# Second attention: scores of two heads issued together, with the transposes, value products and output projection moved one trip later on the tensor, vector and scalar engines

A Trainium2 kernel in raw Bass, reviewed for correctness before it was run.

## The reference

~~~python
import numpy as np
import jax
import jax.numpy as jnp
def _softmax(x, axis=-1):
    return jax.nn.softmax(x, axis=axis)
def _gelu(x):
    return jax.nn.gelu(x, approximate=True)
def _silu(x):
    return jax.nn.silu(x)
def _sigmoid(x):
    return jax.nn.sigmoid(x)
def _layernorm(x, axis=-1, eps=1e-05):
    m = jnp.mean(x, axis=axis, keepdims=True)
    v = jnp.var(x, axis=axis, keepdims=True)
    return (x - m) / jnp.sqrt(v + eps)
def _scatter_add(tgt, idx, src, axis=0):
    return tgt.at[idx].add(src)
def _segment_sum(src, seg, n):
    return jax.ops.segment_sum(src, seg, n)
kernel_name = 'mk_perceiver_d1_seqx_r4_82c844'
def setup_inputs(seed: int=0):
    np.random.seed(seed)
    _w = jnp.asarray
    def _rec_inputs():
        import jax
        import jax.numpy as jnp
        _rk = jax.random.key(seed)
        x = 7.22e-05 + 1 * jax.random.normal(jax.random.fold_in(_rk, 1), (1, 256, 512), jnp.float32)
        _lenS = 256 - jax.random.randint(jax.random.fold_in(_rk, 7), (1,), 0, max(1, 256 // 4) + 1, jnp.int32)
        _lenS2 = 4096 - jax.random.randint(jax.random.fold_in(_rk, 8), (1,), 0, max(1, 4096 // 4) + 1, jnp.int32)
        _ctx_2048P = jax.random.normal(jax.random.fold_in(_rk, 11), (1, 16, 512), jnp.float32)
        _ctx_2048c = jax.random.dirichlet(jax.random.fold_in(_rk, 511), 0.3 * jnp.ones((16,), jnp.float32), (1, 4096))
        _ctx_2048t = jnp.einsum('bsk,bkd->bsd', _ctx_2048c, _ctx_2048P)
        _ctx_2048t = _ctx_2048t * jax.lax.rsqrt(jnp.mean(jnp.square(_ctx_2048t)) + 1e-12) * 0.953939
        ctx_2048 = -0.000514642 + 1.00011 * (_ctx_2048t + 0.3 * jax.random.normal(jax.random.fold_in(_rk, 611), (1, 4096, 512), jnp.float32))
        return (x, ctx_2048)
    x, ctx_2048 = _rec_inputs()
    def _L0_xattn_setup():
        import jax, jax.numpy as jnp
        import numpy as np
        D_MODEL = 512
        NUM_HEADS = 16
        HEAD_DIM = D_MODEL // NUM_HEADS
        def _fq_sym(x, axis):
            s = jnp.max(jnp.abs(x), axis=axis, keepdims=True) / 127.0
            s = jnp.maximum(s, 1e-08)
            q = jnp.clip(jnp.round(x / s), -127.0, 127.0) * s
            return x + jax.lax.stop_gradient(q - x)
        def _fq_unsigned(x, axis):
            s = jnp.max(x, axis=axis, keepdims=True) / 255.0
            s = jnp.maximum(s, 1e-08)
            q = jnp.clip(jnp.round(x / s), 0.0, 255.0) * s
            return x + jax.lax.stop_gradient(q - x)
        key = jax.random.key(seed)
        ks = jax.random.split(key, 8)
        B, N, M, C = (2, 512, 128, D_MODEL)
        return {'x': jax.random.normal(ks[0], (B, N, C), jnp.float32), 'cond': jax.random.normal(ks[1], (B, M, C), jnp.float32), 'Wq': jax.random.normal(ks[2], (C, C), jnp.float32) * 0.02, 'bq': jnp.zeros((C,), jnp.float32), 'Wkv': jax.random.normal(ks[3], (C, 2 * C), jnp.float32) * 0.02, 'bkv': jnp.zeros((2 * C,), jnp.float32), 'Wp': jax.random.normal(ks[4], (C, C), jnp.float32) * 0.02, 'bp': jnp.zeros((C,), jnp.float32)}
    _L0_xattn_all = _L0_xattn_setup()
    _L0_xattn_in = {k: v for k, v in _L0_xattn_all.items() if k in ('Wq', 'bq', 'Wkv', 'bkv', 'Wp', 'bp')}
    del _L0_xattn_all
    def _L0_attn_setup():
        import jax, jax.numpy as jnp
        import numpy as np
        D, NH, DH, DC, DCQ, DHR = (512, 16, 128, 128, 384, 64)
        B, L = (2, 512)
        ROPE_THETA = 10000.0
        def _rope(x):
            dim = x.shape[-1]
            seq = x.shape[1]
            inv_freq = 1.0 / ROPE_THETA ** (jnp.arange(0, dim, 2, dtype=jnp.float32) / dim)
            ang = jnp.arange(seq, dtype=jnp.float32)[:, None] * inv_freq[None, :]
            cos = jnp.concatenate([jnp.cos(ang), jnp.cos(ang)], -1)[None, :, None, :]
            sin = jnp.concatenate([jnp.sin(ang), jnp.sin(ang)], -1)[None, :, None, :]
            x1, x2 = (x[..., :dim // 2], x[..., dim // 2:])
            rot = jnp.concatenate([-x2, x1], -1)
            return x * cos + rot * sin
        key = jax.random.key(seed)
        ks = jax.random.split(key, 9)
        w = lambda k, shp: jax.random.normal(k, shp, jnp.float32) * 0.02
        return dict(x=jax.random.normal(ks[0], (B, L, D), jnp.float32), W_D_Q=w(ks[1], (D, DCQ)), W_U_Q=w(ks[2], (DCQ, NH * DH)), W_Q_R=w(ks[3], (DCQ, NH * DHR)), W_D_KV=w(ks[4], (D, DC)), W_U_K=w(ks[5], (DC, NH * DH)), W_K_R=w(ks[6], (D, NH * DHR)), W_U_V=w(ks[7], (DC, NH * DH)), W_O=w(ks[8], (NH * DH, D)))
    _L0_attn_all = _L0_attn_setup()
    _L0_attn_in = {k: v for k, v in _L0_attn_all.items() if k in ('W_D_Q', 'W_U_Q', 'W_Q_R', 'W_D_KV', 'W_U_K', 'W_K_R', 'W_U_V', 'W_O')}
    del _L0_attn_all
    def _L0_ffn_setup():
        import jax, jax.numpy as jnp
        import numpy as np
        ACT_BITS = 8
        EPS = 1e-05
        def act_quant(x, bits=ACT_BITS):
            qb = float(2 ** (bits - 1))
            scale = qb / jnp.clip(jnp.max(jnp.abs(x), axis=-1, keepdims=True), EPS)
            xq = jnp.clip(jnp.round(x * scale), -qb, qb - 1) / scale
            return x + jax.lax.stop_gradient(xq - x)
        def weight_quant(w):
            scale = 1.0 / jnp.clip(jnp.mean(jnp.abs(w)), EPS)
            wq = jnp.clip(jnp.round(w * scale), -1.0, 1.0) / scale
            return w + jax.lax.stop_gradient(wq - w)
        def fwht(x):
            shape = x.shape
            n = shape[-1]
            x = x.reshape(-1, n)
            h = 1
            while h < n:
                x = x.reshape(-1, n // (2 * h), 2, h)
                a, b = (x[..., 0, :], x[..., 1, :])
                x = jnp.stack([a + b, a - b], axis=-2).reshape(-1, n)
                h *= 2
            return (x * (1.0 / np.sqrt(n)).astype(np.float32)).reshape(shape)
        def bitlinear(x, w):
            return jnp.einsum('bsh,oh->bso', act_quant(x), weight_quant(w))
        def h_bitlinear(x, w):
            return jnp.einsum('bsh,oh->bso', act_quant(fwht(x)), weight_quant(w))
        key = jax.random.key(seed)
        k1, k2, k3, k4 = jax.random.split(key, 4)
        H, I = (512, 2048)
        B, S = (4, 512)
        std_in = 1.0 / np.sqrt(H)
        std_mid = 1.0 / np.sqrt(I)
        return {'x': jax.random.normal(k1, (B, S, H), dtype=jnp.float32), 'w_gate': jax.random.normal(k2, (I, H), dtype=jnp.float32) * std_in, 'w_up': jax.random.normal(k3, (I, H), dtype=jnp.float32) * std_in, 'w_down': jax.random.normal(k4, (H, I), dtype=jnp.float32) * std_mid}
    _L0_ffn_all = _L0_ffn_setup()
    _L0_ffn_in = {k: v for k, v in _L0_ffn_all.items() if k in ('w_gate', 'w_up', 'w_down')}
    del _L0_ffn_all
    return {'x': x, 'ctx_2048': ctx_2048, 'L0_xattn_Wq': _L0_xattn_in['Wq'], 'L0_xattn_bq': _L0_xattn_in['bq'], 'L0_xattn_Wkv': _L0_xattn_in['Wkv'], 'L0_xattn_bkv': _L0_xattn_in['bkv'], 'L0_xattn_Wp': _L0_xattn_in['Wp'], 'L0_xattn_bp': _L0_xattn_in['bp'], 'L0_attn_W_D_Q': _L0_attn_in['W_D_Q'], 'L0_attn_W_U_Q': _L0_attn_in['W_U_Q'], 'L0_attn_W_Q_R': _L0_attn_in['W_Q_R'], 'L0_attn_W_D_KV': _L0_attn_in['W_D_KV'], 'L0_attn_W_U_K': _L0_attn_in['W_U_K'], 'L0_attn_W_K_R': _L0_attn_in['W_K_R'], 'L0_attn_W_U_V': _L0_attn_in['W_U_V'], 'L0_attn_W_O': _L0_attn_in['W_O'], 'L0_ffn_w_gate': _L0_ffn_in['w_gate'], 'L0_ffn_w_up': _L0_ffn_in['w_up'], 'L0_ffn_w_down': _L0_ffn_in['w_down']}
def reference(x, ctx_2048, L0_xattn_Wq, L0_xattn_bq, L0_xattn_Wkv, L0_xattn_bkv, L0_xattn_Wp, L0_xattn_bp, L0_attn_W_D_Q, L0_attn_W_U_Q, L0_attn_W_Q_R, L0_attn_W_D_KV, L0_attn_W_U_K, L0_attn_W_K_R, L0_attn_W_U_V, L0_attn_W_O, L0_ffn_w_gate, L0_ffn_w_up, L0_ffn_w_down):
    import jax
    import jax.numpy as jnp
    def _L0_xattn_ref(x, cond, Wq, bq, Wkv, bkv, Wp, bp):
        import jax, jax.numpy as jnp
        import numpy as np
        D_MODEL = 512
        NUM_HEADS = 16
        HEAD_DIM = D_MODEL // NUM_HEADS
        def _fq_sym(x, axis):
            s = jnp.max(jnp.abs(x), axis=axis, keepdims=True) / 127.0
            s = jnp.maximum(s, 1e-08)
            q = jnp.clip(jnp.round(x / s), -127.0, 127.0) * s
            return x + jax.lax.stop_gradient(q - x)
        def _fq_unsigned(x, axis):
            s = jnp.max(x, axis=axis, keepdims=True) / 255.0
            s = jnp.maximum(s, 1e-08)
            q = jnp.clip(jnp.round(x / s), 0.0, 255.0) * s
            return x + jax.lax.stop_gradient(q - x)
        B, N, C = x.shape
        H, hd = (NUM_HEADS, HEAD_DIM)
        q = (x @ Wq + bq).reshape(1, B * N, H, hd)
        kv = (cond @ Wkv + bkv).reshape(1, -1, 2, H, hd)
        k, v = (kv[:, :, 0], kv[:, :, 1])
        scale = 1.0 / np.sqrt(hd).astype(np.float32)
        q = jnp.transpose(q * scale, (0, 2, 1, 3))
        k = jnp.transpose(k, (0, 2, 1, 3))
        v = jnp.transpose(v, (0, 2, 1, 3))
        q = _fq_sym(q, axis=-1)
        k = _fq_sym(k, axis=-1)
        v = _fq_sym(v, axis=2)
        attn = jnp.einsum('bhqd,bhkd->bhqk', q, k)
        attn = jax.nn.softmax(attn.astype(jnp.float32), axis=-1)
        attn = _fq_unsigned(attn, axis=-1)
        out = jnp.einsum('bhqk,bhkd->bhqd', attn, v)
        out = jnp.transpose(out, (0, 2, 1, 3)).reshape(B, N, C)
        return out @ Wp + bp
    def _L0_attn_ref(x, W_D_Q, W_U_Q, W_Q_R, W_D_KV, W_U_K, W_K_R, W_U_V, W_O):
        import jax, jax.numpy as jnp
        import numpy as np
        D, NH, DH, DC, DCQ, DHR = (512, 16, 128, 128, 384, 64)
        B, L = (2, 512)
        ROPE_THETA = 10000.0
        def _rope(x):
            dim = x.shape[-1]
            seq = x.shape[1]
            inv_freq = 1.0 / ROPE_THETA ** (jnp.arange(0, dim, 2, dtype=jnp.float32) / dim)
            ang = jnp.arange(seq, dtype=jnp.float32)[:, None] * inv_freq[None, :]
            cos = jnp.concatenate([jnp.cos(ang), jnp.cos(ang)], -1)[None, :, None, :]
            sin = jnp.concatenate([jnp.sin(ang), jnp.sin(ang)], -1)[None, :, None, :]
            x1, x2 = (x[..., :dim // 2], x[..., dim // 2:])
            rot = jnp.concatenate([-x2, x1], -1)
            return x * cos + rot * sin
        Bq, Lq, _ = x.shape
        qc = x @ W_D_Q
        q_base = (qc @ W_U_Q).reshape(Bq, Lq, NH, DH)
        q_rope = (qc @ W_Q_R).reshape(Bq, Lq, NH, DHR)
        c = x @ W_D_KV
        k_base = (c @ W_U_K).reshape(Bq, Lq, NH, DH)
        k_rope = (x @ W_K_R).reshape(Bq, Lq, NH, DHR)
        v = (c @ W_U_V).reshape(Bq, Lq, NH, DH)
        q_rope = _rope(q_rope)
        k_rope = _rope(k_rope)
        q = jnp.concatenate([q_base, q_rope], -1)
        k = jnp.concatenate([k_base, k_rope], -1)
        scale = DH ** (-0.5)
        scores = jnp.einsum('bqhd,bkhd->bhqk', q, k) * scale
        attn = jax.nn.softmax(scores, axis=-1)
        out = jnp.einsum('bhqk,bkhd->bqhd', attn, v).reshape(Bq, Lq, NH * DH)
        return out @ W_O
    def _L0_ffn_ref(x, w_gate, w_up, w_down):
        import jax, jax.numpy as jnp
        import numpy as np
        ACT_BITS = 8
        EPS = 1e-05
        def act_quant(x, bits=ACT_BITS):
            qb = float(2 ** (bits - 1))
            scale = qb / jnp.clip(jnp.max(jnp.abs(x), axis=-1, keepdims=True), EPS)
            xq = jnp.clip(jnp.round(x * scale), -qb, qb - 1) / scale
            return x + jax.lax.stop_gradient(xq - x)
        def weight_quant(w):
            scale = 1.0 / jnp.clip(jnp.mean(jnp.abs(w)), EPS)
            wq = jnp.clip(jnp.round(w * scale), -1.0, 1.0) / scale
            return w + jax.lax.stop_gradient(wq - w)
        def fwht(x):
            shape = x.shape
            n = shape[-1]
            x = x.reshape(-1, n)
            h = 1
            while h < n:
                x = x.reshape(-1, n // (2 * h), 2, h)
                a, b = (x[..., 0, :], x[..., 1, :])
                x = jnp.stack([a + b, a - b], axis=-2).reshape(-1, n)
                h *= 2
            return (x * (1.0 / np.sqrt(n)).astype(np.float32)).reshape(shape)
        def bitlinear(x, w):
            return jnp.einsum('bsh,oh->bso', act_quant(x), weight_quant(w))
        def h_bitlinear(x, w):
            return jnp.einsum('bsh,oh->bso', act_quant(fwht(x)), weight_quant(w))
        gate = bitlinear(x, w_gate)
        up = bitlinear(x, w_up)
        intermediate = jax.nn.silu(gate) * up
        return h_bitlinear(intermediate, w_down)
    x = x + _L0_xattn_ref(_layernorm(x, axis=-1), ctx_2048, L0_xattn_Wq, L0_xattn_bq, L0_xattn_Wkv, L0_xattn_bkv, L0_xattn_Wp, L0_xattn_bp)
    x = x + _L0_attn_ref(_layernorm(x, axis=-1), L0_attn_W_D_Q, L0_attn_W_U_Q, L0_attn_W_Q_R, L0_attn_W_D_KV, L0_attn_W_U_K, L0_attn_W_K_R, L0_attn_W_U_V, L0_attn_W_O)
    x = x + _L0_ffn_ref(_layernorm(x, axis=-1), L0_ffn_w_gate, L0_ffn_w_up, L0_ffn_w_down)
    return x
_drawn_inputs = setup_inputs
def setup_inputs(seed=0):
    import zlib
    import numpy as np
    out = dict(_drawn_inputs(seed))
    spreads = {'L0_xattn_bq': (0.0, 0.8), 'L0_xattn_bkv': (0.0, 0.1), 'L0_xattn_bp': (0.0, 0.1)}
    factors = {'L0_xattn_Wq': 7.542,
     'L0_attn_W_D_Q': 8.0,
     'L0_attn_W_U_Q': 8.0,
     'L0_attn_W_Q_R': 8.0,
     'L0_attn_W_D_KV': 3.481,
     'L0_attn_W_U_K': 8.0,
     'L0_attn_W_K_R': 8.0,
     'L0_attn_W_U_V': 3.523,
     'L0_attn_W_O': 3.539}
    for name, (base, spread) in spreads.items():
        noise = np.random.default_rng([zlib.crc32(name.encode()), seed]).standard_normal(out[name].shape)
        drawn = base * np.exp(spread * noise) if base else spread * noise
        out[name] = jnp.asarray(drawn.astype(out[name].dtype))
    for name, factor in factors.items():
        out[name] = (out[name] * factor).astype(out[name].dtype)
    return out
~~~

## The kernel before

This version passed the check below.

Parts that the change does not touch are left out, as marked.

~~~python
from contextlib import ExitStack
import math
import numpy as np
import concourse.bass as bass
from concourse import mybir
F32 = mybir.dt.float32
BF16 = mybir.dt.bfloat16
F16 = mybir.dt.float16
I16 = mybir.dt.int16
ALU = mybir.AluOpType
ACT = mybir.ActivationFunctionType
AX = mybir.AxisListType.X
P = 128
D = 512
N = 256
QT = N // P
M = 4096
KC = D // P
H, HD = 16, 32
G = 4
HG = H // G
TOK = 512
STEPS = M // TOK
SLOTS = 2 * HG
UNITS = H * QT
SCW = 1024
NCH = M // SCW
MAGIC = 12582912.0
EPS = 1e-5
F16_TOP = 16384.0
TINY = 1e-30
LN255 = math.log(255.0)
RING = 5
NH, DH, DR = 16, 128, 64
DCQ, DCV = 384, 128
QC = DCQ // P
I = 2048
IB = I // P
def build(nc, x, ctxT, wk, wv, bk, bvT, wq, bq, wp, bp, wdq, wuq, wqr, wdkv, wuk, wkr, wuv, wo,
          wg, wu, wd, ident, identb, rotate, cosT, sinT, had, out):
    with ExitStack() as es:
        sk_dram = nc.dram_tensor("key_scales", [G, P, P], F32).ap()
        ARENA = 208896 // 4
        arena = es.enter_context(nc.sbuf_tensor("arena", [P, ARENA], F32))
# ... lines 45 to 72 left out
        def small(shape, dt=F32, name=[0]):
            name[0] += 1
            return es.enter_context(nc.sbuf_tensor(f"small{name[0]}", [P] + shape, dt))
# ... lines 76 to 104 left out
        EXTENTS = 2 + STEPS
# ... lines 106 to 129 left out
        ps = es.enter_context(nc.psum_tensor("ps", [P, 8, 512], F32))
        def sem(name):
            return es.enter_context(nc.semaphore(name))
# ... lines 133 to 166 left out
        WCH = 2048
# ... lines 168 to 205 left out
        assert o_tail + 65536 <= o_oall
        oT2 = qbT
        y_sb = at(o_tail, [QT, I])
        ti = at(o_tail + 16384, [QT, I], BF16)
        x1 = o_all
        nmax2 = small([2, QT])
        sum2 = small([2, QT])
        wsum = small([12])
        wmean = small([3])
# ... lines 215 to 218 left out
        MEAN_AT = (0, 10)
        BF = 92
# ... lines 221 to 225 left out
        pj, pja, pjd, rp, rpu = (sem(n) for n in ("job_done", "job_by_act", "job_by_dve", "rotated", "rope_done"))
        sc2, nb2, ex2, pn2, pt2, pe2, av2, as2, wo2 = (sem(n) for n in (
            "scores2", "bias2", "exp2", "p2_scaled", "p2_turned", "p2_stored", "av2", "av2_stored", "wo2_done"))
        xrb = sem("bias_in_residual")
# ... lines 230 to 238 left out
        def rope_after(n):
            r = n - (UQ0 - 1)
            return r if 0 <= r < NROPE else None
        def rope_raw(r):
            return JOBS[KR0 + r][0]
# ... lines 244 to 257 left out
        def jobs():
# ... lines 259 to 262 left out
            out = [(qccT[:, 0:2, :], [(lambda k, m=m: mla["dq"][:, k, m * P:(m + 1) * P], x_of, KC) for m in (0, 1)]),
                   (qccT[:, 2:4, :], [(lambda k: mla["dq"][:, k, 2 * P:3 * P], x_of, KC),
                                      (lambda k: mla["dkv"][:, k, :], x_of, KC)])]
            out += pairs(krT, col("kr"), x_of, KC, NH // 2)
            out += pairs(qrT, col("qr"), q_of, QC, NH // 2)
            out += pairs(kbT, lambda k, m: mla["uk"][:, m * P:(m + 1) * P], c_of, 1, NH)
            out += pairs(qbT, col("uq"), q_of, QC, NH)
            for t in range(QT):
                for c in range(4):
# ... lines 272 to 275 left out
        JOBS = jobs()
        NJ = len(JOBS)
        KR0, QR0, UK0, UQ0, V0 = 2, 6, 10, 18, 26
        NROPE = NH // 2
        need_w = {0: ["dq"], 1: ["dkv"], KR0: ["kr"], QR0: ["qr"], UK0: ["uk"], UQ0: ["uq"], V0: ["uv"]}
        block = es.enter_context(nc.Block())
        SLOT_END = UNITS + 3
        ORDER = (2, 3, 0, 1)
        def ctx_extent(j):
            return 1 + j
        E_WV = EXTENTS - 1
        def extent(e):
            if e == 0:
                return wk_stage, wk16
            if e == E_WV:
                return wv_stage, wv16
            tok = slice((e - 1) * TOK, e * TOK)
            return stage[(e - 1) % len(stage)], [part[:, :, tok] for part in ctx16]
        def extent_loaded(e):
            return ld_wkv[0] if e == 0 else ld_wkv[1] if e == E_WV else ld_ctx[e - 1]
        FIRST_V = [(0, j) for j in (4, 5, 6, 7)]
        def value_steps(s):
            if s < 2:
                return [(0, 2 * s), (0, 2 * s + 1)] if s >= 0 else []
            g, j = (s - 2) // STEPS + 1, (s - 2) % STEPS
            return [(g, j)] if g < G else []
        def value_count(g, j):
            return STEPS * g + (j + 1 if g else (j - 4) % STEPS + 1)
        def values_turned_in(s):
            return (s - 2) // SLOTS if s >= 2 and (s - 2) % SLOTS == 0 and (s - 2) // SLOTS < G else None
        def pair_place(m, j, cp):
            b = (j // 4) * 16 + 8 * cp + j % 4
            return m.rearrange("p (h q) -> p q h", h=H)[:, b:b + 5:4, :]
        @block.sync
        def _(sp):
# ... lines 311 to 366 left out
            for k in range(4):
                sp.wait_ge(tern, 3 * (KC if k < 3 else KC + 2))
                sp.dma_start(wd32[k], wd[:, k]).then_inc(ld_d[k], 16)
            for t in range(QT):
# ... lines 371 to 374 left out
        def _(pe):
# ... lines 376 to 379 left out
            def spread_max(e):
# ... lines 381 to 383 left out
                if e:
                    pe.wait_ge(xs, e)
                pe.matmul(ps[:, 6, 0:P], xmax[:, e:e + 1].broadcast_to([P, P]), id32[:, :], start=True,
                          stop=True).then_inc(xr_, 1)
            def turn_latents():
                for t in range(QT):
# ... lines 390 to 400 left out
            def turn_queries(r):
                pe.wait_ge(s_q4, QT)
                if r:
                    pe.wait_ge(s_qTe, r)
                else:
                    pe.wait_ge(ld_const, 32)
                for hh in range(4):
# ... lines 408 to 412 left out
            def project_keys(j, cp):
                if j:
                    pe.wait_ge(kevac, 2 * (j - 1) + cp + 1)
                for c in (2 * cp, 2 * cp + 1):
                    tok = slice(j * TOK + c * P, j * TOK + (c + 1) * P)
                    for k in range(KC):
                        for i, (cpart, wpart) in enumerate(((0, 0), (0, 1), (1, 0))):
                            last = pe.matmul(ps[:, c, :], ctx16[cpart][:, k, tok], wk16[wpart][:, k, :],
                                             start=(k == 0 and i == 0), stop=(k == KC - 1 and i == 2))
                last.then_inc(kproj, 1)
            def turn_keys(j):
                if not 0 <= j < STEPS:
                    return
                if j == 0:
                    pe.wait_ge(ld_const, 32)
                    pe.wait_ge(s_q32, 1)
                else:
                    pe.wait_ge(kbe, 2 * j)
                pe.wait_ge(kxu, 2 * j + 2)
# ... lines 432 to 444 left out
            def project_values(g, j, bank, ks):
                if ks[0] == 0:
                    free(bank)
                tok = slice(j * TOK, (j + 1) * TOK)
                for k in ks:
                    for i, (wpart, cpart) in enumerate(((0, 0), (0, 1), (1, 0))):
                        last = pe.matmul(ps[:, bank, :], wv16[wpart][:, k, g * P:(g + 1) * P], ctx16[cpart][:, k, tok],
                                         start=(k == 0 and i == 0), stop=(k == KC - 1 and i == 2))
                if ks[-1] == KC - 1:
                    last.then_inc(vproj, 1)
                    read[bank] = (vevac, value_count(g, j))
            def turn_values(g, c):
# ... lines 457 to 461 left out
                last.then_inc(vtr, 1)
                read[7] = (vsd, 2 * g + c + 1) if c < 2 else (vsa, 2 * g + c - 1)
            def scores(u, k):
                h, t = u // QT, u % QT
# ... lines 466 to 470 left out
                if n >= 2:
                    pe.wait_ge(scu, n - 1)
                else:
                    pe.wait_ge(vevac, 2 * n + 2)
                for a in range(2):
                    row = slice(HD * (2 * cp + a), HD * (2 * cp + a + 1))
                    last = pe.matmul(ps[:, 2 * (n % 2) + a, :], qT4[row, h, t * P:(t + 1) * P],
                                     kT[row, h, 4 * r:4 * r + 4, :].rearrange("p a b -> p (a b)"),
                                     start=True, stop=True)
                last.then_inc(scs, 1)
            def turn_p(u, q):
                if q == 0:
                    pe.wait_ge(ex, u + 1)
                bank = 4 + q % 2
                if u == 0 and q < 2:
                    pe.wait_ge(kbe, 2 * STEPS)
                free(bank)
# ... lines 488 to 490 left out
                last.then_inc(tp, 1)
                read[bank] = (tact, 2 * u + q + 1) if q < 2 else (tdve, 2 * u + q - 1)
            def values(u, q):
                h = u // QT
# ... lines 495 to 497 left out
                if u % SLOTS == 0:
                    pe.wait_ge(*((vsd if q < 2 else vsa), 2 * (g + 1)))
                pe.wait_ge(*((tact, 2 * u + q + 1) if q < 2 else (tdve, 2 * u + q - 1)))
                for b in range(8 * q, 8 * q + 8):
                    tile = 16 * (b // 16) + 4 * (b % 4) + b // 4 % 4
# ... lines 503 to 531 left out
            for s in range(UNITS + 2):
# ... lines 533 to 536 left out
                turned = values_turned_in(s)
                inline = steps if turned is None and s >= 2 else []
                if now:
                    scores(s, 0)
# ... lines 541 to 597 left out
                for k in range(KC):
                    last = pe.transpose(ps[:, 4 + t, k * P:(k + 1) * P], xn2[:, t, k * P:(k + 1) * P], id32[:, :])
                last.then_inc(s_xnT, 1)
            pe.wait_ge(s_xnTe, 2 * QT)
            pe.wait_ge(ld_rope, 48)
            for n, (dst, products) in enumerate(JOBS):
                for name in need_w.get(n, []):
                    pe.wait_ge(ld_a[name], 16)
                if n == QR0:
                    pe.wait_ge(pja, 1)
                    pe.wait_ge(pjd, 1)
                if n >= 6:
                    pe.wait_ge(pjd if n % 2 else pja, (n - 6) // 2 + 1)
                width = 512 // len(products)
                for b, (lhs, rhs, kc) in enumerate(products):
                    for k in range(kc):
                        last = pe.matmul(ps[:, n % 6, b * width:(b + 1) * width], lhs(k), rhs(k),
                                         start=(k == 0), stop=(k == kc - 1))
                last.then_inc(pj, 1)
                r = rope_after(n)
                if r is not None:
                    pe.wait_ge(pjd if r % 2 else pja, (KR0 + r) // 2 + 1)
                    if r >= 2:
                        pe.wait_ge(rpu, r - 1)
                    for b in range(2):
                        last = pe.matmul(ps[:, 6 + r % 2, b * N:(b + 1) * N], rot_sb, rope_raw(r)[:, b, :],
                                         start=True, stop=True)
                    last.then_inc(rp, 1)
            pe.wait_ge(pja, NJ // 2)
            pe.wait_ge(pjd, NJ // 2)
            def scores2(h):
                if h == 0:
                    pe.wait_ge(rpu, NROPE)
                if h >= 2:
                    pe.wait_ge(ex2, h - 1)
                a = DR * (h % 2)
                for t in range(QT):
                    o = ps[:, h % 2, t * N:(t + 1) * N]
                    q = slice(t * P, (t + 1) * P)
                    pe.matmul(o, qbT[:, h, q], kbT[:, h, :], start=True, stop=False)
                    last = pe.matmul(o, qrT[a:a + DR, h // 2, q], krT[a:a + DR, h // 2, :], start=False, stop=True)
                last.then_inc(sc2, 1)
            def turn2(h):
                pe.wait_ge(pn2, h + 1)
                if h >= 2:
                    pe.wait_ge(pe2, h - 1)
                for kt in range(QT):
                    for t in range(QT):
                        last = pe.transpose(ps[:, 2 + h % 2, kt * N + t * P:kt * N + (t + 1) * P],
                                            e2[:, h % 2, t, kt * P:(kt + 1) * P], id32[:, :])
                last.then_inc(pt2, 1)
            def values2(h):
                pe.wait_ge(pe2, h + 1)
                if h >= 2:
                    pe.wait_ge(as2, h - 1)
                for kt in range(QT):
                    last = pe.matmul(ps[:, 4 + h % 2, 0:N], v2[:, kt, h * DH:(h + 1) * DH], pT2[:, h % 2, kt, :],
                                     start=(kt == 0), stop=(kt == QT - 1))
                if h in MEAN_AT:
                    a = MEAN_AT.index(h)
                    pe.wait_ge(wgs, 4 * (a + 1))
                    pe.wait_ge(ones_s, 1)
                    last = pe.matmul(ps[:, 4 + h % 2, N:N + 4], ones, wsum[:, 4 * a:4 * a + 4], start=True, stop=True)
                last.then_inc(av2, 1)
            def project2(h):
                pe.wait_ge(as2, h + 1)
                if h == 0:
                    pe.wait_ge(ld_wo, 16)
                for t in range(QT):
                    pe.matmul(ps[:, 6 + t, :], oT2[:, h, t * P:(t + 1) * P], wo_sb[:, h, :],
                              start=(h == 0), stop=(h == NH - 1)).then_inc(wo2, 1)
            for i in range(NH + 3):
                if i < NH:
                    scores2(i)
                if 0 <= i - 1 < NH:
                    turn2(i - 1)
                if 0 <= i - 2 < NH:
                    values2(i - 2)
                if i == NH + 2:
                    pe.wait_ge(wgs, 12)
                    pe.matmul(ps[:, 4, N:N + 4], ones, wsum[:, 8:12], start=True, stop=True).then_inc(wdm, 1)
                if 0 <= i - 3 < NH:
                    project2(i - 3)
            pe.wait_ge(ld_const, 48)
            for t in range(QT):
                pe.wait_ge(xis, t + 1)
                for k in range(KC):
                    last = pe.transpose(ps[:, 4 + t, :].bitcast(BF16)[:, k * P:(k + 1) * P],
                                        xi[:, t, k * P:(k + 1) * P], idb[:, :])
                last.then_inc(xit, 1)
            pe.wait_ge(tern, 24)
            pe.wait_ge(xie, QT)
            for n in range(QT * 4):
                t, c = n // 4, n % 4
                if n >= 4:
                    pe.wait_ge(gd, n - 3)
                for b, w in ((0, wgb), (1, wub)):
                    for k in range(KC):
                        last = pe.matmul(ps[:, 4 * b + n % 4, :], xiT[:, k, t * P:(t + 1) * P],
                                         w[k][:, c * 512:(c + 1) * 512], start=(k == 0), stop=(k == KC - 1))
                last.then_inc(gp, 1)
            def hadamard(n):
                pe.wait_ge(ue, n + 1)
                if n >= 2:
                    pe.wait_ge(ye, n - 1)
                else:
                    pe.wait_ge(gd, 7 + n)
                for b in range(4):
                    last = pe.matmul(ps[:, 6 + n % 2, b * P:(b + 1) * P], uT[:, n % 2, b, :], had_sb,
                                     start=True, stop=True)
                last.then_inc(hp, 1)
            def down(t):
                if t == 0:
                    pe.wait_ge(wdr, 4)
                for b in range(IB):
                    if b % 8 == 0:
# ... lines 714 to 726 left out
            for t in range(QT):
                pe.wait_ge(fw, t + 1)
                pe.wait_ge(fwp, t + 1)
                for n in range(4 * t, 4 * t + 4):
                    if n >= 2:
                        pe.wait_ge(ue, n - 1)
                    else:
                        pe.wait_ge(gd, 5 + n)
                    for b in range(4):
# ... lines 736 to 745 left out
        def _(dve):
            linked = [0]
            def link(ins):
                linked[0] += 1
                ins.then_inc(chain, 1)
                dve.wait_ge(chain, linked[0])
            def round_to(dst, src, mark):
                dve.tensor_scalar(dst, src, MAGIC, -MAGIC, ALU.add, ALU.add).then_inc(mark, 1)
            def variance(src, make=None):
                for t in range(QT):
                    if make:
                        link(make(t))
                    link(dve.bn_stats(stats[:, t, :], src[:, t, :]))
                    ins = dve.bn_aggr(mv[:, t, :], stats[:, t, :])
                link(ins)
                dve.tensor_scalar(rstd[:, :], mv[:, :, 1], EPS, None, ALU.add).then_inc(s_var, 1)
            def normalize(src, dst, n):
# ... lines 763 to 770 left out
            def round_queries():
                dve.wait_ge(s_qs, 1)
                heads = q32.rearrange("p t (h d) -> p (t h) d", h=H)
                link(dve.tensor_reduce(qmax[:, :], heads, AX, ALU.max, apply_absolute_value=True))
                link(dve.tensor_scalar(sq[:, :], qmax[:, :], 1.0 / 127.0, 1e-8, ALU.mult, ALU.max))
                link(dve.reciprocal(qinv[:, :], sq[:, :]))
# ... lines 777 to 790 left out
            def split_inverse(e):
                if e >= EXTENTS:
                    return
                dve.wait_ge(xst, 2 * e + 2)
                ins = dve.reciprocal(xscale[:, e:e + 1], xunit[:, e:e + 1])
                if e == E_WV:
                    ins = dve.tensor_scalar(unscale_v[:, :], xunit[:, 1:1 + STEPS], xunit[:, e:e + 1], None, ALU.mult)
                elif e:
                    ins = dve.tensor_scalar(unscale_k[:, e - 1:e], xunit[:, e:e + 1], xunit[:, 0:1], None, ALU.mult)
                ins.then_inc(xs, 1)
            def low_part(e):
                if e >= EXTENTS:
# ... lines 803 to 806 left out
            def key_evacuate(j, cp):
                if not 0 <= j < STEPS:
                    return
                dve.wait_ge(kproj, 2 * j + cp + 1)
                if j == 0 and cp == 0:
                    dve.wait_ge(ld_bk, 16)
                dve.scalar_tensor_tensor(k32[:, cp], ps[:, 2 * cp:2 * cp + 2, :], unscale_k[:, j:j + 1],
                                         bk_sb.unsqueeze(1).broadcast_to([P, 2, D]), ALU.mult, ALU.add).then_inc(kevac, 1)
            def key_max(j, cp):
# ... lines 816 to 818 left out
                dve.tensor_reduce(pair_place(skall, j, cp), k32[:, cp].rearrange("p a (h d) -> p a h d", d=HD), AX,
                                  ALU.max, apply_absolute_value=True).then_inc(kmax, 1)
            def key_scale(j, cp):
                if not 0 <= j < STEPS:
# ... lines 823 to 842 left out
            def max_values(g, j):
                n = value_count(g, j)
                dve.wait_ge(vevac, n)
                dve.tensor_reduce(vmax[:, j:j + 1], v32[:, j * TOK:(j + 1) * TOK], AX, ALU.max,
                                  apply_absolute_value=True).then_inc(vabs, 1)
                if n == STEPS * (g + 1):
                    dve.wait_ge(vabs, STEPS * (g + 1))
# ... lines 850 to 860 left out
            def store_values(g, c):
                dve.wait_ge(vtr, NCH * g + c + 1)
                if g and c == 0:
                    dve.wait_ge(pv, NCH * SLOTS * g)
                dve.tensor_copy(vI[:, 8 * c:8 * c + 8, :].rearrange("p a b -> p (a b)"),
                                ps[:, 7, :].bitcast(I16)).then_inc(vsd, 1)
            def scale_scores(u, k):
# ... lines 868 to 870 left out
                dve.wait_ge(scs, n + 1)
                if u < 2 and k == 0:
                    dve.wait_ge(s_qT, 4)
                    dve.wait_ge(skt, 1)
# ... lines 875 to 938 left out
            for s in range(SLOT_END):
# ... lines 940 to 973 left out
                if now:
                    exp_bias(s)
                if late and s % 2 == 0:
                    out_scale((s - 2) // 2)
                if s == UNITS + 1:
# ... lines 979 to 994 left out
            for n in range(NJ):
                dst, products = JOBS[n]
                if n % 2:
                    dve.wait_ge(pj, n + 1)
                    if len(products) == 2:
                        dve.tensor_copy(dst, ps[:, n % 6, :].rearrange("p (a b) -> p a b", a=2)).then_inc(pjd, 1)
                    else:
                        dve.tensor_copy(dst, ps[:, n % 6, :]).then_inc(pjd, 1)
                if n == UQ0 - 1:
                    dve.wait_ge(ld_rope, 48)
                if rope_after(n) is not None:
                    rope(rope_after(n))
            def ternary(i):
                c, step = i // 3, i % 3
                a, k = c // KC, c % KC
                w = (wg32, wu32)[a][:, k, :]
                if i:
                    dve.wait_ge(tern, i)
                if i % 12 == 0:
                    dve.wait_ge(wgs, 4 * (a + 1))
                if step == 0:
                    dve.tensor_scalar(w, w, winv[:, a:a + 1], MAGIC, ALU.mult, ALU.add).then_inc(tern, 1)
                elif step == 1:
                    dve.tensor_scalar(w, w, MAGIC + 1.0, MAGIC - 1.0, ALU.min, ALU.max).then_inc(tern, 1)
                else:
                    dve.tensor_scalar((wgb, wub)[a][k], w, -MAGIC, None, ALU.add).then_inc(tern, 1)
            def mean_of(a, total):
                link(dve.tensor_scalar(wmean[:, a:a + 1], total, 1.0 / (I * D), EPS, ALU.mult, ALU.max))
                link(dve.reciprocal(winv[:, a:a + 1], wmean[:, a:a + 1]))
            def tern_at(i):
                return i - 3 if 3 <= i < 9 else i - 7 if 13 <= i < 19 else None
            def clip_down(k):
                dve.wait_ge(wdch, k + 1)
                dve.tensor_scalar(wd32[k], wd32[k], MAGIC + 1.0, MAGIC - 1.0, ALU.min, ALU.max).then_inc(wdclip, 1)
            for i in range(NH + 3):
                h = i - 1
                if 0 <= h < NH:
                    dve.wait_ge(ex2, h + 1)
                    link(dve.reciprocal(sum2[:, h % 2, :], sum2[:, h % 2, :]))
                    for t in range(QT):
                        ins = dve.tensor_scalar(e2[:, h % 2, t, :], e2[:, h % 2, t, :], sum2[:, h % 2, t:t + 1],
                                                None, ALU.mult)
                    ins.then_inc(pn2, 1)
                if i < NH:
                    dve.wait_ge(sc2, i + 1)
                    if i >= 2:
                        dve.wait_ge(ex2, i - 1)
                    link(dve.tensor_reduce(nmax2[:, i % 2, :], ps[:, i % 2, :].rearrange("p (t k) -> p t k", t=QT),
                                           AX, ALU.max))
                    dve.tensor_scalar(nmax2[:, i % 2, :], nmax2[:, i % 2, :], -DH ** -0.5, None,
                                      ALU.mult).then_inc(nb2, 1)
                if tern_at(i) is not None:
                    ternary(2 * tern_at(i))
                h = i - 2
                if 0 <= h < NH:
                    dve.wait_ge(av2, h + 1)
                    if h in MEAN_AT:
                        a = MEAN_AT.index(h)
                        link(dve.tensor_reduce(wmean[:, a:a + 1], ps[:, 4 + h % 2, N:N + 4], AX, ALU.add))
                        mean_of(a, wmean[:, a:a + 1])
                    dve.tensor_copy(oT2[:, h, :], ps[:, 4 + h % 2, 0:N]).then_inc(as2, 1)
                if tern_at(i) is not None:
                    ternary(2 * tern_at(i) + 1)
            def scales_of(c):
                link(dve.tensor_scalar(amax[:, c], amax[:, c], EPS, 1.0 / 128.0, ALU.max, ALU.mult))
                link(dve.reciprocal(ascale[:, c], amax[:, c]))
            def to_units(src, t):
                return dve.tensor_scalar(src, src, ascale[:, t:t + 1], MAGIC, ALU.mult, ALU.add)
            def clip(dst, src):
                return dve.tensor_scalar(dst, src, MAGIC + 127.0, -MAGIC, ALU.min, ALU.add)
            def residual2(t):
                dve.wait_ge(wo2, QT * (NH - 1) + t + 1)
                return dve.tensor_tensor(x1[:, t, :], x1[:, t, :], ps[:, 6 + t, :], ALU.add)
            dve.wait_ge(wdm, 1)
            link(dve.tensor_reduce(wmean[:, 2:3], ps[:, 4, N:N + 4], AX, ALU.add))
            mean_of(2, wmean[:, 2:3])
            dve.sem_inc(wdsc, 1)
            layernorm(x1, xn3, 2, residual2)
            dve.wait_ge(s_xn, 3 * QT)
            for t in range(QT):
                ins = dve.tensor_reduce(amax[:, t:t + 1], xn3[:, t, :], AX, ALU.max, apply_absolute_value=True)
            link(ins)
            scales_of(slice(0, QT))
            for t in range(QT):
                ins = to_units(xn3[:, t, :], t)
            link(ins)
            for t in range(QT):
                clip(xi[:, t, :], xn3[:, t, :]).then_inc(xis, 1)
            for a in range(2):
                ins = dve.tensor_scalar(deq[:, a, :], amax[:, :], wmean[:, a:a + 1], None, ALU.mult)
            link(ins)
            dve.sem_inc(wum, 1)
            for k in range(4):
# ... lines 1088 to 1093 left out
            for t in range(QT):
                for c in range(4):
                    gated(4 * t + c)
                dve.wait_ge(gd, 4 * t + 4)
                butterflies(dve, t, slice(0, BF), bfd, fw)
            for t in range(QT):
                dve.wait_ge(ye, 4 * t + 4)
                link(dve.tensor_reduce(amax[:, t:t + 1], y_sb[:, t, :], AX, ALU.max, apply_absolute_value=True))
                scales_of(slice(t, t + 1))
                link(to_units(y_sb[:, t, :], t))
                for half in range(2):
                    part = slice(half * I // 2, (half + 1) * I // 2)
                    clip(ti[:, t, part], y_sb[:, t, part]).then_inc(tis, 1)
                link(dve.tensor_scalar(deq[:, 2, t:t + 1], amax[:, t:t + 1], wmean[:, 2:3], None, ALU.mult))
# ... lines 1108 to 1112 left out
        def _(pool):
# ... lines 1114 to 1123 left out
            for k in range(4):
                pool.wait_ge(wdclip, k + 1)
                pool.wait_ge(tern, 3 * (KC + (3 if k < 2 else 4)))
                pool.tensor_scalar(wdb[k], wd32[k], 1.0, -MAGIC, ALU.mult, ALU.add).then_inc(wdr, 1)
            for t in range(QT):
                pool.wait_ge(gd, 4 * t + 4)
                butterflies(pool, t, slice(BF, P), bfp, fwp)
        @block.scalar
        def _(act):
# ... lines 1133 to 1152 left out
            def bound(e):
# ... lines 1154 to 1156 left out
                act.wait_ge(extent_loaded(e), 16)
                act.activation(high.bitcast(BF16), src, ACT.Abs, accum_out=xmax[:, e:e + 1]).then_inc(xm, 1)
            def high_part(e):
                if e >= EXTENTS:
                    return
                src, (high, low) = extent(e)
                act.wait_ge(xs, e + 1)
                act.activation(high, src, ACT.Copy, scale=xscale[:, e:e + 1]).then_inc(xhi, 1)
            def store_keys(j):
                if not 0 <= j < STEPS:
# ... lines 1167 to 1175 left out
            def store_projected_values(g, j, bank):
                act.wait_ge(vproj, value_count(g, j))
                if g:
                    act.wait_ge(vint, NCH * g)
                else:
                    act.wait_ge(kxu, 2 * STEPS)
                act.activation(v32[:, j * TOK:(j + 1) * TOK], ps[:, bank, :], ACT.Identity,
                               scale=unscale_v[:, j:j + 1], bias=bv_sb[:, g:g + 1]).then_inc(vevac, 1)
            def exponentials(u):
                i = (u % QT) * H + u // QT
                act.wait_ge(eb, u + 1)
                act.activation(p16[u % 2], sc[:, u % 2, :], ACT.Exp, bias=ebias[:, u % 2:u % 2 + 1],
                               scale=sq[:, i:i + 1], accum_out=rsum[:, u:u + 1]).then_inc(ex, 1)
            def store_pT(u, q):
                act.wait_ge(tp, NCH * u + q + 1)
# ... lines 1191 to 1225 left out
            for s in range(UNITS + 2):
# ... lines 1227 to 1236 left out
                if prev:
                    store_pT(s - 1, 0)
                if turned is None and s >= 2:
                    for g, j in steps:
                        store_projected_values(g, j, 7)
                if prev:
                    store_pT(s - 1, 1)
                if s < 2:
                    store_projected_values(*steps[1], 6)
                elif turned is not None:
                    for g, j in steps:
                        store_projected_values(g, j, 7)
            for t in range(QT):
                act.wait_ge(oxt, t + 1)
                act.activation(oTx[:, :, t * P:(t + 1) * P], ps[:, t, :].rearrange("p (k a) -> p k a", k=G),
                               ACT.Copy).then_inc(oxe, 1)
            std(1)
            for t in range(QT):
                act.wait_ge(s_xnT, QT + t + 1)
                act.activation(xnT2[:, :, t * P:(t + 1) * P], ps[:, 4 + t, :].rearrange("p (k a) -> p k a", k=KC),
                               ACT.Copy).then_inc(s_xnTe, 1)
            def abs_sum(w, column):
                if column:
                    act.wait_ge(wgs, column)
                act.activation(junk, w, ACT.Abs, accum_out=wsum[:, column:column + 1]).then_inc(wgs, 1)
            for n in range(0, NJ, 2):
                dst, products = JOBS[n]
                act.wait_ge(pj, n + 1)
                if len(products) == 2:
                    act.activation(dst, ps[:, n % 6, :].rearrange("p (a b) -> p a b", a=2), ACT.Copy).then_inc(pja, 1)
                else:
                    act.activation(dst, ps[:, n % 6, :], ACT.Copy).then_inc(pja, 1)
                if n in (V0 - 2, V0):
                    act.wait_ge(ld_g, 16)
                    abs_sum(wg32[:, (n - V0 + 2) // 2, :], (n - V0 + 2) // 2)
            for i in range(NH + 1):
                if i < NH:
                    act.wait_ge(nb2, i + 1)
                    if i >= 2:
                        act.wait_ge(pt2, i - 1)
                    for t in range(QT):
                        ins = act.activation(e2[:, i % 2, t, :], ps[:, i % 2, t * N:(t + 1) * N], ACT.Exp,
                                             bias=nmax2[:, i % 2, t:t + 1], scale=DH ** -0.5,
                                             accum_out=sum2[:, i % 2, t:t + 1])
                    ins.then_inc(ex2, 1)
                h = i - 1
                if h >= 0:
                    act.wait_ge(pt2, h + 1)
                    if h >= 2:
                        act.wait_ge(av2, h - 1)
                    act.activation(pT2[:, h % 2, :, :], ps[:, 2 + h % 2, :].rearrange("p (a b) -> p a b", a=QT),
                                   ACT.Copy).then_inc(pe2, 1)
                if i < 2:
                    abs_sum(wg32[:, 2 + i, :], 2 + i)
                elif 7 <= i < 11:
                    act.wait_ge(ld_u, 16)
                    abs_sum(wu32[:, i - 7, :], KC + i - 7)
                elif i in (11, 12, 13, 16):
                    k = min(i - 11, 3)
                    act.wait_ge(ld_d[k], 16)
                    abs_sum(wd32[k], 2 * KC + k)
            std(2)
            act.wait_ge(ones_s, 1)
            act.activation(junk[:, 0:1], ones[:, 0:1], ACT.Silu).then_inc(achain, 1)
            act.wait_ge(achain, 1)
            for t in range(QT):
                act.wait_ge(xit, t + 1)
                act.activation(xiT[:, :, t * P:(t + 1) * P],
                               ps[:, 4 + t, :].bitcast(BF16)[:, 0:D].rearrange("p (k a) -> p k a", k=KC),
                               ACT.Copy).then_inc(xie, 1)
            act.wait_ge(wum, 1)
            for n in range(QT * 4):
                act.wait_ge(gp, n + 1)
                if n >= 4:
                    act.wait_ge(gd, n - 3)
                act.activation(sil[:, n % 4, :], ps[:, n % 4, :], ACT.Silu,
                               scale=deq[:, 0, n // 4:n // 4 + 1]).then_inc(ga, 1)
            def store_y(n):
                act.wait_ge(hp, n + 1)
                act.activation(y_sb[:, n // 4, (n % 4) * 512:(n % 4 + 1) * 512], ps[:, 6 + n % 2, :], ACT.Copy,
                               scale=I ** -0.5).then_inc(ye, 1)
            for n in range(8):
                act.wait_ge(ut, n + 1)
                act.wait_ge(gd, min(7 + n, 8))
                if n >= 2:
                    act.wait_ge(hp, n - 1)
# ... lines 1323 to 1333 left out
def constants():
    f = np.float32
    inv = (1.0 / f(10000.0) ** (np.arange(0, DR, 2, dtype=f) / f(DR))).astype(f)
    ang = np.arange(N, dtype=f)[:, None] * inv[None, :]
    cos = np.concatenate([np.cos(ang)] * 4, -1).astype(f).T
    sin = np.concatenate([np.sin(ang)] * 4, -1).astype(f).T
    rotate = np.zeros((P, P), f)
    for m in range(P):
        if m % DR < DR // 2:
            rotate[m + DR // 2, m] = -1.0
        else:
            rotate[m - DR // 2, m] = 1.0
    had = np.ones((1, 1), f)
    while had.shape[0] < P:
# ... lines 1348 to 1350 left out
def kernel(x, ctx_2048, L0_xattn_Wq, L0_xattn_bq, L0_xattn_Wkv, L0_xattn_bkv, L0_xattn_Wp, L0_xattn_bp,
# ... lines 1352 to 1360 left out
    arrays = dict(
# ... lines 1362 to 1370 left out
        had=c["had"])
    nc = bacc.Bacc("TRN2", target_bir_lowering=False, num_devices=1)
    ins, fed = {}, {}
    for name, a in arrays.items():
        a = np.ascontiguousarray(a)
        fed["in_" + name] = a
        ins[name] = nc.dram_tensor("in_" + name, a.shape, mybir.dt.from_np(a.dtype), kind="ExternalInput").ap()
    out = nc.dram_tensor("out_y", (N, D), F32, kind="ExternalOutput").ap()
    build(nc, out=out, **ins)
    r = run_bass_kernel_spmd(nc, [fed], core_ids=[0])
    return r.results[0]["out_y"].reshape(1, N, D)
~~~

## The change

The MLA score products are issued for a pair of heads at a time, so that the two 64-row rope products, which sit on different row halves of the array and write different PSUM banks, can run side by side. To give the exponentials slack, the transposes, the evacuation of P, the value products and the projection each move one trip later in the software pipeline. The scalar engine now stores the transposed P of head i-2 before it computes the exponentials of head i, which also replaces the separate wait that freed `e2`.

~~~diff
--- before.py
+++ after.py
@@ -627,17 +627,21 @@
             pe.wait_ge(pjd, NJ // 2)
             def scores2(h):
                 if h == 0:
                     pe.wait_ge(rpu, NROPE)
-                if h >= 2:
-                    pe.wait_ge(ex2, h - 1)
-                a = DR * (h % 2)
+                else:
+                    pe.wait_ge(ex2, h)
                 for t in range(QT):
-                    o = ps[:, h % 2, t * N:(t + 1) * N]
                     q = slice(t * P, (t + 1) * P)
-                    pe.matmul(o, qbT[:, h, q], kbT[:, h, :], start=True, stop=False)
-                    last = pe.matmul(o, qrT[a:a + DR, h // 2, q], krT[a:a + DR, h // 2, :], start=False, stop=True)
-                last.then_inc(sc2, 1)
+                    for b in range(2):
+                        pe.matmul(ps[:, b, t * N:(t + 1) * N], qbT[:, h + b, q], kbT[:, h + b, :],
+                                  start=True, stop=False)
+                    for b in range(2):
+                        a = slice(DR * b, DR * (b + 1))
+                        last = pe.matmul(ps[:, b, t * N:(t + 1) * N], qrT[a, h // 2, q], krT[a, h // 2, :],
+                                         start=False, stop=True)
+                        if t == QT - 1:
+                            last.then_inc(sc2, 1)
             def turn2(h):
                 pe.wait_ge(pn2, h + 1)
                 if h >= 2:
                     pe.wait_ge(pe2, h - 1)
@@ -665,20 +669,20 @@
                     pe.wait_ge(ld_wo, 16)
                 for t in range(QT):
                     pe.matmul(ps[:, 6 + t, :], oT2[:, h, t * P:(t + 1) * P], wo_sb[:, h, :],
                               start=(h == 0), stop=(h == NH - 1)).then_inc(wo2, 1)
-            for i in range(NH + 3):
-                if i < NH:
+            for i in range(NH + 4):
+                if i < NH and i % 2 == 0:
                     scores2(i)
-                if 0 <= i - 1 < NH:
-                    turn2(i - 1)
                 if 0 <= i - 2 < NH:
-                    values2(i - 2)
-                if i == NH + 2:
+                    turn2(i - 2)
+                if 0 <= i - 3 < NH:
+                    values2(i - 3)
+                if i == NH + 3:
                     pe.wait_ge(wgs, 12)
                     pe.matmul(ps[:, 4, N:N + 4], ones, wsum[:, 8:12], start=True, stop=True).then_inc(wdm, 1)
-                if 0 <= i - 3 < NH:
-                    project2(i - 3)
+                if 0 <= i - 4 < NH:
+                    project2(i - 4)
             pe.wait_ge(ld_const, 48)
             for t in range(QT):
                 pe.wait_ge(xis, t + 1)
                 for k in range(KC):
@@ -1025,9 +1029,9 @@
                 return i - 3 if 3 <= i < 9 else i - 7 if 13 <= i < 19 else None
             def clip_down(k):
                 dve.wait_ge(wdch, k + 1)
                 dve.tensor_scalar(wd32[k], wd32[k], MAGIC + 1.0, MAGIC - 1.0, ALU.min, ALU.max).then_inc(wdclip, 1)
-            for i in range(NH + 3):
+            for i in range(NH + 4):
                 h = i - 1
                 if 0 <= h < NH:
                     dve.wait_ge(ex2, h + 1)
                     link(dve.reciprocal(sum2[:, h % 2, :], sum2[:, h % 2, :]))
@@ -1044,9 +1048,9 @@
                     dve.tensor_scalar(nmax2[:, i % 2, :], nmax2[:, i % 2, :], -DH ** -0.5, None,
                                       ALU.mult).then_inc(nb2, 1)
                 if tern_at(i) is not None:
                     ternary(2 * tern_at(i))
-                h = i - 2
+                h = i - 3
                 if 0 <= h < NH:
                     dve.wait_ge(av2, h + 1)
                     if h in MEAN_AT:
                         a = MEAN_AT.index(h)
@@ -1268,25 +1272,23 @@
                     act.activation(dst, ps[:, n % 6, :], ACT.Copy).then_inc(pja, 1)
                 if n in (V0 - 2, V0):
                     act.wait_ge(ld_g, 16)
                     abs_sum(wg32[:, (n - V0 + 2) // 2, :], (n - V0 + 2) // 2)
-            for i in range(NH + 1):
-                if i < NH:
-                    act.wait_ge(nb2, i + 1)
-                    if i >= 2:
-                        act.wait_ge(pt2, i - 1)
-                    for t in range(QT):
-                        ins = act.activation(e2[:, i % 2, t, :], ps[:, i % 2, t * N:(t + 1) * N], ACT.Exp,
-                                             bias=nmax2[:, i % 2, t:t + 1], scale=DH ** -0.5,
-                                             accum_out=sum2[:, i % 2, t:t + 1])
-                    ins.then_inc(ex2, 1)
-                h = i - 1
+            for i in range(NH + 2):
+                h = i - 2
                 if h >= 0:
                     act.wait_ge(pt2, h + 1)
                     if h >= 2:
                         act.wait_ge(av2, h - 1)
                     act.activation(pT2[:, h % 2, :, :], ps[:, 2 + h % 2, :].rearrange("p (a b) -> p a b", a=QT),
                                    ACT.Copy).then_inc(pe2, 1)
+                if i < NH:
+                    act.wait_ge(nb2, i + 1)
+                    for t in range(QT):
+                        ins = act.activation(e2[:, i % 2, t, :], ps[:, i % 2, t * N:(t + 1) * N], ACT.Exp,
+                                             bias=nmax2[:, i % 2, t:t + 1], scale=DH ** -0.5,
+                                             accum_out=sum2[:, i % 2, t:t + 1])
+                    ins.then_inc(ex2, 1)
                 if i < 2:
                     abs_sum(wg32[:, 2 + i, :], 2 + i)
                 elif 7 <= i < 11:
                     act.wait_ge(ld_u, 16)
~~~

## The check

The check is the build for the chip, then a run in the instruction-level simulator with its race detector on. The run must end, and the outputs must be finite and agree with the reference within bounds. The ways it can end:

A. it passes
B. a data race: two accesses to the same memory (SBUF, PSUM or DRAM) that nothing orders, a PSUM bank conflict among them
C. a semaphore race: a wait that different increments can meet, or an increment or clear that is not ordered with a wait and can change what the wait sees
D. deadlock or hang: instructions wait on each other for ever, whether the build finds the cycle, the simulator stops, or the run times out
E. NaN or inf turns up in an output or on the way
F. wrong values: finite, but they differ from the reference by more than the check allows
G. a read of memory that was never written or still holds another tile's data, or an access out of bounds
H. the build refuses the kernel: no space, an operand or instruction that the hardware rules do not allow, or a check of the builder such as low-precision accumulation
I. the chip stops the program with an error

## The review, before the run

**Score banks 0 and 1.** `scores2(h)` runs on even trips only and fills head h in bank 0 and head h+1 in bank 1. At `t == QT - 1` it increments `sc2` once per bank, so 8 calls give 16 increments against DVE's `sc2 >= i + 1`. Reuse is guarded by `pe.wait_ge(ex2, h)`, so heads h-2 and h-1 have been exponentiated. Their DVE maxima precede that through `nb2`. Safe.

**Accumulation groups.** The open groups interleave across banks, never within one. The t=1 start in a bank comes after that bank's t=0 group has closed. The Trainium skill's PSUM page says a starting matmul clears written bits over its whole bank, not data, so the finished half survives. The two row halves write different banks. Head and partition indices match the old `h // 2` and `DR * (h % 2)`.

**`e2`, `sum2`, `nmax2`.** ACT trip i first waits `pt2 >= i - 1`, then overwrites slot i%2. That covers the transposes of head i-2 and, through `pn2`, DVE's use of `sum2`. DVE's `ex2 >= i - 1` protects `nmax2`. Safe.

**`pT2`, banks 2 to 5.** `pe2 >= h - 1`, `av2 >= h - 1` and `as2 >= h - 1` still hold for each two-slot ring. The last mean matmul into bank 4 follows `project2(14)`, which waits `as2 >= 15`. `oT2` aliases `qbT`, but head h is overwritten only after `av2`, which is later than its scores. Safe.

**Deadlock.** The first trips run through:
- Scores 0 and 1 give `sc2` 2, then `nb2` 1, `ex2` 1, `pn2` 1, `nb2` 2, `ex2` 2.
- PE trip 2 then issues scores 2 and 3 and `turn2(0)`.
- PE trip 4 needs `ex2` 4, which needs only the first half of DVE trip 3.

The pattern repeats. `wgs` still reaches 2+2+4+4 = 12, and `ld_d[3]` needs `tern` 18, reached at DVE trip 15, before ACT trip 16. No cycle found.

**The weight means riding on the value products.** This is the place that deserves the least trust. `MEAN_AT = (0, 10)` ties the two means to heads 0 and 10. DVE computes `winv` through `mean_of(a, ...)` when it evacuates that head. The evacuation moved from `h = i - 2` to `h = i - 3`. `tern_at(i)` is unchanged: `i - 3 if 3 <= i < 9 else i - 7 if 13 <= i < 19`.

- Before: head 0 was evacuated on trip 2, so `winv[:, 0:1]` existed when trip 3 ran `ternary(0)`. Head 10 was evacuated on trip 12, before `ternary(12)` on trip 13.
- After: head 0 is evacuated on trip 3. In that trip the body runs `ternary(2 * tern_at(i))` first and the `h = i - 3` block second. `ternary(0)` is step 0: `dve.tensor_scalar(w, w, winv[:, a:a + 1], MAGIC, ALU.mult, ALU.add)`, and it reads `winv[:, 0:1]` before the reciprocal that first writes it.
- The same happens on trip 13: `ternary(12)` reads `winv[:, 1:2]` before head 10's `mean_of(1, ...)`.

The wait in front is `wgs >= 4` or `wgs >= 8`. That proves the absolute sums are done, not the mean or its reciprocal. Both operations are on DVE in program order, with the waits of `link` between them, so no race or hang arises; the order itself is wrong. No visible line writes `winv` earlier, and nothing shown suggests that the omitted declarations initialise it.

The unwritten SBUF scalar holds NaN in the simulator. `wg32[:, 0, :]`, and later `wu32[:, 0, :]`, become NaN and feed `wgb[0]` and `wub[0]`, hence every gate and up product. If the min/max clip happened to drop NaN, the chunk would become a constant and the result would be finite but wrong. An explicit report of the unwritten read is the other possibility.

**Shapes and space.** Nothing new is allocated and all operand shapes are the old ones.

Chances: A 3, B 3, C 1, D 2, E 52, F 8, G 29, H 1, I 1.
Forecast: E.

## The result

The version read memory that it had not written, or went out of bounds.

~~~text
RuntimeError: Attempt to read data for sbuf tensor small29 (id: 35) accessed memory that's uninitialized
~~~

## The repair

A later version passed the same check. Against the failing version:

~~~diff
--- before.py
+++ after.py
@@ -1020,19 +1020,19 @@
                     dve.tensor_scalar(w, w, winv[:, a:a + 1], MAGIC, ALU.mult, ALU.add).then_inc(tern, 1)
                 elif step == 1:
                     dve.tensor_scalar(w, w, MAGIC + 1.0, MAGIC - 1.0, ALU.min, ALU.max).then_inc(tern, 1)
                 else:
                     dve.tensor_scalar((wgb, wub)[a][k], w, -MAGIC, None, ALU.add).then_inc(tern, 1)
             def mean_of(a, total):
                 link(dve.tensor_scalar(wmean[:, a:a + 1], total, 1.0 / (I * D), EPS, ALU.mult, ALU.max))
                 link(dve.reciprocal(winv[:, a:a + 1], wmean[:, a:a + 1]))
             def tern_at(i):
-                return i - 3 if 3 <= i < 9 else i - 7 if 13 <= i < 19 else None
+                return i - 4 if 4 <= i < 10 else i - 8 if 14 <= i < 20 else None
             def clip_down(k):
                 dve.wait_ge(wdch, k + 1)
                 dve.tensor_scalar(wd32[k], wd32[k], MAGIC + 1.0, MAGIC - 1.0, ALU.min, ALU.max).then_inc(wdclip, 1)
             for i in range(NH + 4):
                 h = i - 1
                 if 0 <= h < NH:
                     dve.wait_ge(ex2, h + 1)
                     link(dve.reciprocal(sum2[:, h % 2, :], sum2[:, h % 2, :]))
                     for t in range(QT):
~~~

## Why

**The fault.** In the code shown, `winv[:, 0:1]` is written only by `mean_of(0, ...)`, through `link(dve.reciprocal(winv[:, a:a + 1], wmean[:, a:a + 1]))`. On the vector engine `mean_of(0, ...)` and `mean_of(1, ...)` run when the heads of `MEAN_AT = (0, 10)` are evacuated. The change moved that evacuation from `h = i - 2` to `h = i - 3`. It left the consumer's schedule alone: `return i - 3 if 3 <= i < 9 else i - 7 if 13 <= i < 19 else None`.

Trips of the vector engine's loop, counted out:

- Before the change, head 0 was evacuated on trip 2. `ternary(0)` ran on trip 3, when `tern_at(3)` is 0.
- After the change, head 0 is evacuated on trip 3. In that trip `ternary(2 * tern_at(i))` stands above the `h = i - 3` block.

So `ternary(0)` runs first. With `i // 3` equal to 0 and `i % 3` equal to 0 it is step 0 of the first chunk of `wg32`: `dve.tensor_scalar(w, w, winv[:, a:a + 1], MAGIC, ALU.mult, ALU.add)`. It reads column 0 of `winv`, which the code shown first writes later in the same trip.

The wait in front, `dve.wait_ge(wgs, 4 * (a + 1))`, counts the absolute sums done on the scalar engine, not the mean or its reciprocal. Both instructions sit on one engine, the read first in program order; the run reported neither a hang nor a race.

The simulator stopped at the read: "Attempt to read data for sbuf tensor small29 (id: 35) accessed memory that's uninitialized".

The second matrix repeats the pattern. Head 10 moved from trip 12 to trip 13, and `ternary(12)` runs on trip 13 ahead of it. The run stopped before that could show, so this half is not run.

**The repair.** One line changes: `return i - 4 if 4 <= i < 10 else i - 8 if 14 <= i < 20 else None`. `ternary(0)` now falls on trip 4, one trip after head 0's `mean_of(0, ...)`. `ternary(12)` falls on trip 14, one trip after head 10's. The loop `for i in range(NH + 4)` has trips 0 to 19, so both windows of six trips fit and all 24 ternary steps still run.

This cures the order; it does not merely silence the check. No memset was added, and each read of `winv` in `ternary` now follows its write.

The later consumers still fit. `wd32[3]` waits for `tern` 18, which `ternary(17)` now supplies on vector trip 16. That trip needs from the scalar engine only work of its trip 15 or earlier, while the scalar engine waits for `ld_d[3]` on its trip 16. The passing run agrees.

The paired `scores2`, the later `turn2`, `values2` and `project2`, and the reordered scalar loop are untouched by the repair and are part of the version that passed.

**What is not settled.** The message names `small29`, and the declaration of `winv` is among the omitted lines, so the identity is inferred. It rests on the repair touching only the trips on which `ternary` runs, and on `winv` being the only operand of `ternary` whose write order against it changed.

## On a chip

Yes, by the code: the vector engine would multiply `wg32[:, 0, :]`, and later `wu32[:, 0, :]`, by whatever the columns of `winv` held, so one slice of the gate matrix and one of the up matrix would normally be rounded at a wrong scale and the feed-forward output would be wrong. Nothing shown says a chip would report the read or stop; none of this was run on a chip.

## The review in hindsight

The review found the cause and chose another letter: it forecast E with 52 and gave G 29.

The deciding step was right. It compared the moved `h = i - 3` block with the unchanged `tern_at`, counted trips 3 and 13, and noted that `ternary` stands above the evacuation in the same trip. It also saw that the `wgs` wait does not cover the mean.

The slip came after the sentence "The unwritten SBUF scalar holds NaN in the simulator." From there the review followed NaN into `wgb[0]`, `wub[0]` and every gate and up product. It took it as likelier that the read would be let through, and put "An explicit report of the unwritten read" second. The question was how the version fails first. The read of the unwritten scalar comes before any result made from it, so a report of that read precedes any NaN found downstream. The NaN path needed the read to pass in silence, and the review did not set out that order of events.

## What to carry to other kernels

When a software pipeline stage moves by a trip, list everything that rides on it, including side results such as a mean computed in the same block, and recount the trip of each consumer with its own schedule function. Where producer and consumer share a trip, compare their order in the loop body. A semaphore that counts an earlier stage does not prove that the value in between has been written. When an unwritten operand is found, consider that this simulator may stop at the read itself, as it did here, before any later NaN is seen.
